# A change to a kernel

A Trainium2 kernel in raw Bass for eight cores. Each change is traced through the code before it is run; then its result is given, and at the end why.

## The inputs

From the reference program:

~~~python
kernel_name = 'mk_decoder_preln_d1_seqx_r8_2d7449'
~~~

The reference program's inputs, by name, type and shape, before any split over the cores:

~~~text
x: float32 [2, 256, 512]
ctx_4096: float32 [2, 512, 512]
L0_attn_norm_w: float32 [512]
L0_attn_in_proj_w: float32 [18560, 512]
L0_attn_conv_w: float32 [10240, 4]
L0_attn_conv_b: float32 [10240]
L0_attn_dt_bias: float32 [128]
L0_attn_A_log: float32 [128]
L0_attn_Dp: float32 [128]
L0_attn_gnorm_w: float32 [8192]
L0_attn_out_proj_w: float32 [512, 8192]
L0_xattn_x1_scale: float32 [1]
L0_xattn_x1_zp: float32 [1]
L0_xattn_x2_scale: float32 [1]
L0_xattn_x2_zp: float32 [1]
L0_ffn_W_up: float32 [512, 512]
L0_ffn_gate_w: float32 [4, 512]
L0_ffn_expert_bias: float32 [4]
L0_ffn_lora_A: float32 [4, 8, 512]
L0_ffn_lora_B: float32 [4, 512, 8]
~~~

## The kernel

This version passes the check below. Parts that the changes do not touch are left out, as marked.

~~~python
from contextlib import ExitStack
import numpy as np
import concourse.bass as bass
from concourse import mybir
P = 128
D_MODEL = 512
HALF = D_MODEL // 2
KT = D_MODEL // P
SEQS, SEQ = 2, 256
CORES = 8
OWN = SEQS * SEQ // CORES
WIN = SEQ
HIST = WIN - OWN
# ... lines 14 to 20 stand in the diff
HB = 8
HD = 64
DUO = 4 * HD
# ... lines 24 to 28 left out
QRAW = 5
TAPS = 4
CONVS = 2 + PAIRS
# ... lines 32 to 46 left out
class Steps:
    def __init__(self, sem, names):
        self.sem, self.names, self.made = sem, list(names), 0
    def did(self, ins, name):
        assert self.names[self.made] == name, (self.names[self.made], name)
        self.made += 1
# ... lines 53 to 60 stand in the diff
        top = [(nc.sbuf_base + 63) // 64 * 64]
        def put(name, shape, dt=F32, at=top):
            size = int(np.prod(shape[1:])) * (2 if dt == BF16 else 4)
            t = nc.alloc_sbuf_tensor_at(name, shape, dt, offset=at[0])
            at[0] += (size + 31) // 32 * 32
            return t
        ident = put("ident", [P, P])
        ident_bf = put("ident_bf", [P, P], BF16)
        pair = put("pair", [P, P])
        upper = put("upper", [P, P])
# ... lines 71 to 82 stand in the diff
        stats = put("stats", [P, 2, 6])
        mv = put("mv", [P, 2, 2])
        var_e = put("var_e", [P, 1])
        rstd_t = put("rstd_t", [P, 1])
        warm = put("warm", [P, 2])
# ... lines 88 to 92 left out
        dt_h = put("dt_h", [P, WIN])
        acs_h = put("acs_h", [P, WIN])
        f_tab = put("f_tab", [P, GROUPS, DUOS, 2, 4])
        acs_col = put("acs_col", [P, GROUPS, HB])
        dt_col = put("dt_col", [P, GROUPS, HB])
        eacs_col = put("eacs_col", [P, GROUPS, HB])
        early = [top[0]]
        xt = put("xt", [P, 2, D_MODEL])
# ... lines 101 to 110 stand in the diff
        fsrc = put("fsrc", [P, P + HIST])
        colsrc = put("colsrc", [P, 3, 2, OWN])
        ctx_raw = put("ctx_raw", [P, KT, D_MODEL], at=early)
        wup = put("wup", [P, KT, D_MODEL], at=early)
        acc = put("acc", [OWN, D_MODEL], at=early)
# ... lines 116 to 122 stand in the diff
        wo_raw = put("wo_raw", [P, QRAW, 2, D_MODEL])
        w_hi = put("w_hi", [P, WRING, D_MODEL], F32R)
# ... lines 125 to 171 left out
        assert top[0] <= nc.sbuf_usable_end, (top[0], nc.sbuf_usable_end)
        def bank(name):
            return stack.enter_context(nc.psum_tensor(name, [P, 512], F32))
# ... lines 175 to 185 stand in the diff
        gate_in = [sem(f"gate_in{i}") for i in range(QRAW)]
        wo_in = [sem(f"wo_in{i}") for i in range(QRAW)]
# ... lines 188 to 192 left out
        pool_pre = Steps(sem("pool_pre"), (
            "half", "zero_ident", "zero_ident_bf", "zero_pair", "ones_upper", "one_row", "ones_f0", "ones_f1",
            "zero_osum", "ident", "ident_bf", "pair0", "pair1", "pair2", "upper", "causal0", "causal1",
            "scale0", "scale1", "rstd", "residual"))
# ... lines 197 to 207 stand in the diff
        proj_made = sem("proj_made")
        tapped = sem("tapped")
# ... lines 210 to 251 left out
        def has(g):
            return 0 <= g < GROUPS
# ... lines 254 to 275 left out
        def _(sp):
            def load_bc(g):
                past(sp, proj_made, slot(g - 2, -1) + 1)
                sp.dma_start(bc_raw[:, g % 2], w_bc[g]).then_inc(bc_in[g % 2], 16)
            def load_hid(g, half):
                m = 2 * g + half
                before, part = divmod(m - HRAW, 2)
# ... lines 283 to 290 stand in the diff
                first = 0 if g == 0 else 4 * g + QRAW - 4
                for n in range(first, min(4 * (g + 1) + QRAW - 4, 4 * GROUPS)):
                    past(sp, out_made, n - QRAW + 1)
                    sp.dma_start(wo_raw[:, n % QRAW], w_out[n]).then_inc(wo_in[n % QRAW], 16)
            def load_rows(g):
                past(sp, diff_made, g - 1)
# ... lines 297 to 311 stand in the diff
            sp.dma_start(acs_rows.rearrange("b h t -> (b h) t"), acs_h[:, HIST:WIN]).then_inc(rows_out, 16)
            sp.wait_ge(rows_out, 16)
            load_rows(0)
            load_rows(1)
            for g in range(1, GROUPS + 1):
                if has(g):
                    load_gate(g)
# ... lines 319 to 326 left out
                if g == 1:
                    sp.wait_ge(*pool_pre.until("residual"))
                    sp.dma_start(ctx_raw[:], ctx_in).then_inc(ctx_loaded, 16)
                if g == 4:
                    for dst, src in ((wup, w_up), (wz, w_z), (lb, lora_b)):
                        sp.dma_start(dst[:], src).then_inc(ffn_in, 16)
            sp.wait_ge(*vec_tail.until("res"))
            for b in range(2):
                sp.dma_start(out[:, b * HALF:(b + 1) * HALF], res[b * OWN:(b + 1) * OWN]).then_inc(stored, 16)
            sp.wait_ge(stored, 32)
        @block.gpsimd
        def _(pool):
# ... lines 339 to 346 left out
            pool.wait_ge(*pool_pre.until("zero_osum"))
# ... lines 348 to 350 left out
            for n, base in enumerate((0, OWN, -OWN)):
                pool_pre.did(nc.gpsimd.affine_select(out=pair[:], in_=pair[:], compare_op=ALU.not_equal, fill=1.0,
                                                     base=base, pattern=[[-1, P]], channel_multiplier=1), f"pair{n}")
                pool.wait_ge(*pool_pre.until(f"pair{n}"))
            pool_pre.did(nc.gpsimd.affine_select(out=upper[:], in_=upper[:], compare_op=ALU.is_ge, fill=0.0, base=0,
                                                 pattern=[[1, P]], channel_multiplier=-1), "upper")
            pool.wait_ge(*pool_pre.until("upper"))
            for b in range(2):
                own = slice(b * OWN, (b + 1) * OWN)
                pool_pre.did(nc.gpsimd.tensor_copy(causal[own, :], upper[own, own]), f"causal{b}")
                pool.wait_ge(*pool_pre.until(f"causal{b}"))
            for b in range(2):
                pool.wait_ge(*vec_pre.until(f"ms{b}"))
                pool_pre.did(nc.gpsimd.tensor_tensor(rms[:, b:b + 1], ms_e[:, b:b + 1], half_f[:, 0:1], ALU.pow),
                             f"scale{b}")
            pool.wait_ge(*vec_pre.until("var"))
            pool_pre.did(nc.gpsimd.tensor_tensor(rstd_t[:], var_e[:], half_f[:, 0:1], ALU.pow), "rstd")
            def low_parts(k):
                for n in tiles_of(k):
                    pool.wait_ge(w_hi_made, n + 1)
                    nc.gpsimd.tensor_tensor(w_lo[:, n % WRING, :], raw_of(n)[0], w_hi[:, n % WRING, :].bitcast(F32),
# ... lines 372 to 378 stand in the diff
                                        acs_col[:, g, :].unsqueeze(2).to_broadcast([P, HB, OWN]), ALU.subtract
                                        ).then_inc(diff_made, 1)
# ... lines 381 to 383 left out
                nc.gpsimd.tensor_tensor(skip[:], pair[:, 0:OWN].unsqueeze(1).to_broadcast([P, HB, OWN]),
                                        d_all[:, g, :].unsqueeze(2).to_broadcast([P, HB, OWN]), ALU.mult
# ... lines 386 to 390 left out
            def skip_mixed(g):
                pool.wait_ge(dt_mixed, g + 1)
                pool.wait_ge(skip_made, g + 1)
                nc.gpsimd.tensor_tensor(mix[:], mix[:], skip[:], ALU.add).then_inc(mix_made, 1)
# ... lines 395 to 398 left out
            def residual():
# ... lines 400 to 403 left out
                pool.wait_ge(*pool_pre.until("residual"))
            low_parts(0)
            low_parts(1)
            def step(g, i, k):
# ... lines 408 to 419 left out
                if i == (2 if g else 3) and has(g):
                    own_differences(g)
            slots(step)
            pool.wait_ge(rstd_made, GROUPS)
            for n in range(2):
                pool.wait_ge(*vec_tail.until(f"var{n}"))
                pool_tail.did(nc.gpsimd.tensor_tensor(rstd2[:, n:n + 1], var2[:, n:n + 1], half_f[0:OWN, 0:1], ALU.pow),
# ... lines 427 to 439 stand in the diff
                    act.wait_ge(loaded, count)
                    if n >= WRING:
# ... lines 442 to 449 stand in the diff
                                                 scale=nw[:, k:k + 1]), f"hf{k}")
            act.wait_ge(*act_pre.until("hf1"))
            for j in range(2):
                if j:
# ... lines 454 to 464 stand in the diff
                past(act, silu_made, k - 1)
                if k == 0:
                    act.wait_ge(*act_pre.until("conv_half"))
                parts = ((0, 0, 0, WIN), (1, WIN + OWN, WIN, OWN)) if i == 0 else tuple(
                    (2 * i + t, t * WIN, t * WIN, WIN) for t in range(2))
                for c, at, to, n in parts:
                    ins = nc.scalar.activation(cacc[:, k % 2, to:to + n], src[:, at:at + n], ACT.Identity,
                                               bias=conv_all[:, g, c, TAPS:TAPS + 1],
                                               scale=conv_all[:, g, c, TAPS - 1:TAPS])
# ... lines 474 to 483 left out
            def decay(g):
                act.wait_ge(diff_made, g + 1)
                nc.scalar.activation(dec[:], dec[:], ACT.Relu, scale=-1.0).then_inc(fall_made, 1)
                act.wait_ge(fall_made, g + 1)
                nc.scalar.activation(dec[:], dec[:], ACT.Exp, scale=-1.0).then_inc(decay_made, 1)
            def tanh_gate(g):
                act.wait_ge(gate_projected, KT * (g + 1))
                past(act, gate_made, g)
                nc.scalar.activation(thg[:], ps_g[:], ACT.Tanh, scale=0.5).then_inc(gate_tanh, 1)
            def squares(g):
                act.wait_ge(yg_made, g + 1)
                past(act, ss_summed, g)
                nc.scalar.activation(ysq[:], yg[:], ACT.Square, accum_out=ssq[:]).then_inc(ssq_made, 1)
            def context_scaled(k):
# ... lines 498 to 500 left out
                nc.scalar.activation(ctx_raw[:, k], ctx_raw[:, k], ACT.Relu, scale=inv[:, 1:2], bias=cst[:, 3:4]
                                     ).then_inc(ctx_scaled, 1)
            def context_levels(k):
                act.wait_ge(ctx_rounded, k + 1)
                nc.scalar.activation(lvl2[:, k], ctx_raw[:, k], ACT.Identity, bias=unround[:, 0:1]
# ... lines 506 to 514 stand in the diff
                                                 bias=acs_h[:, HIST - 1:HIST]), "fex")
                own = acs_h[:, HIST:WIN].unsqueeze(1).to_broadcast([P, 2, OWN])
                act_pre.did(nc.scalar.activation(colsrc[:, 0], own, ACT.Copy), "acs_twice")
                act_pre.did(nc.scalar.activation(colsrc[:, 2], own, ACT.Exp), "eacs_twice")
# ... lines 519 to 528 stand in the diff
                        act.dma_start(d_all[b * OWN:(b + 1) * OWN], d_tab[b:b + 1].to_broadcast([OWN, GROUPS, HB])
                                      ).then_inc(late_tabs_in, 16)
                if k:
                    high_parts(k + 2)
                if i == 2 and has(g):
# ... lines 534 to 540 left out
                if has(g):
                    tanh_conv(i, k)
                if i == (4 if g == LAST else 3) and has(g):
                    tanh_gate(g)
                if i == 3 and has(g) and g:
                    decay(g)
                if k == SLOTS:
# ... lines 548 to 553 stand in the diff
            act.wait_ge(*vec_tail.until("aff2"))
            act_tail.did(nc.scalar.activation(n_t[:], ps_p[0][0:OWN, :], ACT.Identity, scale=aff[:, 0:1],
                                              bias=aff[:, 1:2]), "affine")
            act.wait_ge(*pe_tail.until("lvl1_turned"))
            act_tail.did(nc.scalar.copy(lvl1_t[:].rearrange("d k t -> d (k t)"),
# ... lines 559 to 562 left out
        def _(pe):
# ... lines 564 to 567 left out
            def keep_warm(bank, n):
                for _ in range(n):
                    nc.tensor.matmul(bank[:, 0:P], ident_bf[:], ident_bf[:], start=True, stop=True)
            pe.wait_ge(*pool_pre.until("ident_bf"))
            keep_warm(ps_g, FIRST_WARM_UP)
            pe.wait_ge(*pool_pre.until("ident"))
# ... lines 574 to 580 left out
            def project_split(dst, n):
                pe.wait_ge(w_lo_made, n + 1)
                for k in range(KT):
                    if n == 0:
                        pe.wait_ge(*act_pre.until(f"hhi{k // 2}"))
# ... lines 586 to 589 left out
            def project(g, i, k):
                dst = ps_p[k % 2]
                past(pe, silu_made, k - 1)
                if i == 0:
                    project_split(dst[:, 0:WIN], TILES * g)
                    pe.wait_ge(bc_in[g % 2], 16 * (g // 2 + 1))
                    for kk in range(KT):
                        ins = nc.tensor.matmul(dst[:, WIN:WIN + P], bc_raw[:, g % 2, 1, kk * P:(kk + 1) * P],
                                               h_f[:, kk, P:WIN], start=(kk == 0), stop=(kk == KT - 1))
                else:
                    for t, n in enumerate(tiles_of(k)):
# ... lines 601 to 606 stand in the diff
                for k in range(KT):
                    ins = nc.tensor.matmul(ps_o[:, 0:WIN], wdt[:, k * P:(k + 1) * P], h_f[:, k, :],
                                           start=(k == 0), stop=(k == KT - 1))
                pe_pre.did(ins, "dt")
            def turn_tables():
                pe.wait_ge(*vec_pre.until("f1"))
                pe.wait_ge(*act_pre.until("eacs_twice"))
# ... lines 614 to 622 stand in the diff
                past(pe, hcf_made, DUOS * (g - 1) + 3)
                pe.wait_ge(silu_made, slot(g, -1) + 1)
                dst = ps_t[BC % 2]
                for t in range(2):
                    nc.tensor.matmul(dst[:, t * OWN:(t + 1) * OWN], b_t[:, t * P:(t + 1) * P], c_t[:, g % 2, :],
# ... lines 628 to 632 left out
            def turn_duo(g, d, at):
# ... lines 634 to 645 left out
                for c in range(2):
                    for t in range(2):
                        ins = nc.tensor.transpose(ps_t[at % 2][:, (2 * c + t) * P:(2 * c + t + 1) * P],
                                                  hid[:, k % 2, t, c * P:(c + 1) * P], ident[:])
                ins.then_inc(turned, 1)
            def from_old(g, duos=(0, 1)):
# ... lines 652 to 657 stand in the diff
                    for b, part in enumerate(rows):
                        dst = ps_s[b * OWN:(b + 1) * OWN, at].rearrange("i (d c) -> i d c", c=DUO)
                        ins = nc.tensor.matmul(dst, cb_old[part, t, :],
# ... lines 661 to 664 left out
            def among_own(g, heads=range(HB)):
# ... lines 666 to 668 left out
                for h in heads:
                    for b in range(2):
                        own = slice(b * OWN, (b + 1) * OWN)
# ... lines 672 to 676 left out
            def project_gate(g):
                past(pe, gate_made, g)
                for k in range(KT):
                    n = KT * g + k
                    pe.wait_ge(gate_in[n % QRAW], 16 * (n // QRAW + 1))
                    for b in range(2):
                        ins = nc.tensor.matmul(ps_g[b * OWN:(b + 1) * OWN, :], h_f[:, k, HIST:WIN],
                                               gate_raw[:, n % QRAW, b * BLOCK:(b + 1) * BLOCK],
                                               start=(k == 0), stop=(k == KT - 1))
                    ins.then_inc(gate_projected, 1)
            def turn_y(g):
                pe.wait_ge(yg_made, g + 1)
                pe.wait_ge(hcf_made, DUOS * (g + 1) + (1 if has(g + 1) else 0))
# ... lines 690 to 692 left out
            def sum_squares(g):
                pe.wait_ge(ssq_made, g + 1)
                pe.wait_ge(ysum_made, g + 1)
                nc.tensor.matmul(ps_d[:, 0:1], pair[:], ssq[:], start=True, stop=True).then_inc(ss_summed, 1)
            def project_out(g, parts=range(4)):
                pe.wait_ge(yt_kept, g + 1)
                past(pe, out_added, g)
                for s in parts:
                    n = 4 * g + s
                    pe.wait_ge(wo_in[n % QRAW], 16 * (n // QRAW + 1))
# ... lines 703 to 713 left out
            def step(g, i, k):
# ... lines 715 to 719 left out
                if i == 0:
# ... lines 721 to 727 left out
                    if has(c):
                        turn_duo(c, 3, DUO3)
                if i == 1:
                    if has(c):
                        from_old(c, (1,) if c == LAST else (0, 1))
# ... lines 733 to 738 stand in the diff
                        keep_warm(ps_p[0], WARM_UP // 4)
                    if g == 0:
                        products_bc(g)
# ... lines 742 to 748 stand in the diff
                        turn_tables()
                    if has(g):
                        turn_duo(g, 1, DUO1)
                    if has(c):
                        turn_y(c)
                    if c == LAST:
                        keep_warm(ps_p[0], WARM_UP // 4)
# ... lines 756 to 766 left out
            pe.wait_ge(out_added, GROUPS)
# ... lines 768 to 811 left out
        def _(dve):
            def after(steps, name):
                dve.wait_ge(*steps.until(name))
            for b in range(2):
                dve.wait_ge(x_in[b], 16)
# ... lines 817 to 820 left out
                vec_pre.did(nc.vector.tensor_scalar(ms_e[:, b:b + 1], mv[:, b, 1:2], 1.0 + EPS, EPS * EPS, ALU.mult,
                                                    ALU.add), f"ms{b}")
            vec_pre.did(nc.vector.tensor_scalar_add(var_e[:], mv[:, 1, 1:2], EPS), "var")
            for b in range(2):
                after(pool_pre, f"scale{b}")
                vec_pre.did(nc.vector.tensor_scalar(hs[:, b, :], xt[:, b, :], mv[:, b, 0:1], rms[:, b:b + 1],
                                                    ALU.subtract, ALU.mult), f"hs{b}")
# ... lines 828 to 834 stand in the diff
                                                    nw[:, k:k + 1], None, ALU.mult), f"hf{k}")
            for j in range(2):
                after(act_pre, f"hhi{j}")
                kk = slice(2 * j, 2 * j + 2)
                vec_pre.did(nc.vector.tensor_tensor(h_lo[:, kk, :], h_f[:, kk, :], h_hi[:, kk, :].bitcast(F32),
                                                    ALU.subtract), f"hlo{j}")
            def conv(g, i, k):
                dve.wait_ge(tapped, k + 1)
                src = ps_p[k % 2]
                for j in range(1, TAPS):
                    for t in range(2):
# ... lines 846 to 848 left out
                        if i == 0 and t == 1:
                            dst = cacc[:, k % 2, WIN:WIN + OWN]
                            seen = src[:, WIN + OWN - j:WIN + P - j]
                        else:
                            dst = cacc[:, k % 2, t * WIN + j:(t + 1) * WIN]
                            seen = src[:, t * WIN:(t + 1) * WIN - j]
                        nc.vector.scalar_tensor_tensor(
                            out=dst, in0=seen, scalar=conv_all[:, g, c, TAPS - 1 - j:TAPS - j], in1=dst,
                            op0=ALU.mult, op1=ALU.add).then_inc(conved, 1)
# ... lines 858 to 893 left out
            def mix_cb(g):
                dve.wait_ge(decay_made, g + 1)
                dve.wait_ge(cb_made, g + 1)
                past(dve, ydiag_made, g)
                nc.vector.tensor_tensor(mix[:], dec[:], cb[:].unsqueeze(1).to_broadcast([P, HB, OWN]), ALU.mult
# ... lines 899 to 904 stand in the diff
                                        ).then_inc(yold_scaled, 1)
                dve.wait_ge(ydiag_made, g + 1)
                dve.wait_ge(yold_scaled, g + 1)
                nc.vector.tensor_tensor(y_sum[:], ps_d[:], y_old[:], ALU.add).then_inc(ysum_made, 1)
# ... lines 909 to 913 left out
            def keep_y(g):
# ... lines 915 to 918 left out
                nc.vector.tensor_tensor(
                    y_t[:].rearrange("c s b i -> c (s b) i"), ps_t[YT % 2][:].rearrange("c (s i) -> c s i", s=8),
                    gn_all[:, g, :].unsqueeze(2).to_broadcast([P, 8, OWN]), ALU.mult).then_inc(yt_kept, 1)
# ... lines 922 to 931 left out
            def add_out(g):
# ... lines 933 to 936 left out
                else:
                    after(pool_pre, "residual")
# ... lines 939 to 976 stand in the diff
                    vec_pre.did(nc.vector.tensor_tensor_scan(acs_h[:, t], one_row[:, 0:t.stop - t.start], ac_h[:, t],
                                                             0.0, ALU.mult, ALU.add), name)
            def factors():
                vec_pre.did(nc.vector.tensor_copy(colsrc[:, 1], dt_h[:, HIST:WIN].unsqueeze(1).to_broadcast(
                    [P, 2, OWN])), "dt_twice")
                after(act_pre, "fex")
                vec_pre.did(nc.vector.tensor_tensor(fsrc[:, 0:P], fex[:, 0:P], dt_h[:, 0:P], ALU.mult), "f0")
                after(pool_pre, "ones_f1")
                vec_pre.did(nc.vector.tensor_tensor(fsrc[:, P + OWN:P + 2 * OWN], fex[:, P:HIST], dt_h[:, P:HIST],
                                                    ALU.mult), "f1")
            def tables():
                after(pe_pre, "tables")
                turned_f = [ps_s[:, j * P:(j + 1) * P].rearrange("t (g d h) -> t g d h", d=DUOS, h=4) for j in range(3)]
                vec_pre.did(nc.vector.tensor_copy(f_tab[:, :, :, 0, :], turned_f[0]), "tab_f0")
                for b in range(2):
# ... lines 992 to 1005 stand in the diff
                scales.did(nc.vector.reciprocal(inv[:, 1:2], cst[:, 2:3]), "inv1")
                scales.did(nc.vector.tensor_scalar(shift[:, 0:1], cst[:, 1:2], -1.0, MID, ALU.mult, ALU.add), "shift0")
                scales.did(nc.vector.tensor_scalar(shift[:, 1:2], cst[:, 3:4], -1.0, MID, ALU.mult, ALU.add), "shift1")
# ... lines 1009 to 1029 left out
            def step(g, i, k):
# ... lines 1031 to 1037 left out
                if i == 4:
# ... lines 1039 to 1042 left out
                    elif has(g):
                        silu_gate(g)
                    if has(c) and c < LAST:
                        keep_y(c)
                    if g == LAST:
# ... lines 1048 to 1058 stand in the diff
                    if has(c):
                        keep_hid(c, 3, DUO3)
# ... lines 1061 to 1131 left out
            tail(nc.vector.tensor_reduce(lmax[:], hit[:], AX_X, ALU.max), "first")
# ... lines 1133 to 1142 left out
def kernel(**inputs):
# ... lines 1144 to 1151 left out
    w_hid = stationary(w[d_inner:2 * d_inner]).reshape(2 * GROUPS, 4, P, D_MODEL).transpose(0, 2, 1, 3)
    w_b = stationary(w[2 * d_inner:2 * d_inner + GROUPS * P])
    w_c = stationary(w[2 * d_inner + GROUPS * P:2 * d_inner + 2 * GROUPS * P])
    w_gate = w[:d_inner].reshape(GROUPS, GCH, KT, P).transpose(0, 2, 3, 1).reshape(GROUPS * KT, P, GCH)
    w_out = a["L0_attn_out_proj_w"].T.reshape(GROUPS, 2, 4, P, D_MODEL).transpose(0, 2, 3, 1, 4)
    conv = np.concatenate([a["L0_attn_conv_w"], a["L0_attn_conv_b"][:, None]], axis=1)
    hid_c = conv[:d_inner].reshape(GROUPS, PAIRS, P, TAPS + 1)
    bc_c = conv[d_inner:].reshape(2, GROUPS, 1, P, TAPS + 1)
    shared = {
        "w_hid": w_hid,
# ... lines 1162 to 1173 stand in the diff
            KT, P, NZ).transpose(1, 0, 2),
        "lora_b": a["L0_ffn_lora_B"].transpose(0, 2, 1).reshape(LORA, D_MODEL),
        "consts": np.concatenate([a["L0_xattn_x1_scale"], a["L0_xattn_x1_zp"], a["L0_xattn_x2_scale"],
                                  a["L0_xattn_x2_zp"], a["L0_ffn_expert_bias"]]).reshape(1, 8),
    }
    shared = {name: np.ascontiguousarray(value) for name, value in shared.items()}
    own_inputs = []
    for core in range(CORES):
        seq, part = divmod(core, SEQ // OWN)
        before = HIST - part * OWN
        window = np.zeros((WIN, D_MODEL), a["x"].dtype)
        window[before:] = a["x"][seq, :WIN - before]
        live = np.ones((1, WIN), np.float32)
# ... lines 1187 to 1194 stand in the diff
        value = own_inputs[0].get(name, shared.get(name))
        args.append(nc.dram_tensor("in_" + name, value.shape, F32, kind="ExternalInput").ap())
    acs_rows = nc.dram_tensor("acs_rows", (2 * GROUPS, HB, OWN), F32, kind="Internal").ap()
    out = nc.dram_tensor("out", (OWN, D_MODEL), F32, kind="ExternalOutput").ap()
    decoder_program(nc, *args, acs_rows, out)
# ... lines 1200 to 1202 left out
~~~

## The check

Each version is built for the chip and then run in the instruction-level simulator with its race detector on. The run must end, and the outputs must be finite and agree with the reference within bounds. A version can fail by a data race, a semaphore race, a deadlock, NaN or inf, wrong values, a read of memory that it has not written, or a refusal by the build. The simulator fills memory that was never written with NaN and refuses most reads of bytes that still belong to an earlier tile.

## Change 1, to the kernel above

~~~diff
--- before.py
+++ after.py
@@ -14,7 +14,8 @@
 GROUPS = 8
 LAST = GROUPS - 1
 WARM_UP = 44
-FIRST_WARM_UP = 56
+FIRST_WARM_UP = 40
+SECOND_WARM_UP = 12
 GCH = 1024
 PAIRS = GCH // P
 BLOCK = GCH // 2
@@ -53,8 +54,7 @@
         ins.then_inc(self.sem, 1)
     def until(self, name):
         return self.sem, self.names.index(name) + 1
-def decoder_program(nc, x_win, live_in, w_hid, w_bc, w_gate, w_dt, conv_tab, d_tab, gn_tab, nw_tab, dtb_tab,
-                    alog_tab, w_out, ctx_in, w_up, w_z, lora_b, consts, acs_rows, out):
+def decoder_program(nc, x_win, live_in, w_hid, w_bc, w_gate, w_dt, small_tab, d_tab, gn_tab, w_out, ctx_in, w_up, w_z, lora_b, consts, acs_rows, out):
     with ExitStack() as stack:
         def sem(name):
             return stack.enter_context(nc.semaphore(name))
@@ -71,12 +71,13 @@
         causal = put("causal", [P, OWN])
         half_f = put("half_f", [P, 2])
         one_row = put("one_row", [P, HIST])
-        nw = put("nw", [P, KT])
-        dtb = put("dtb", [P, 1])
-        alog = put("alog", [P, 1])
+        small = put("small", [P, KT + 2 + GROUPS * CONVS * (TAPS + 1)])
+        nw, dtb, alog = small[:, 0:KT], small[:, KT:KT + 1], small[:, KT + 1:KT + 2]
+        conv_flat = small[:, KT + 2:]
+        conv_all = conv_flat.rearrange("p (g c t) -> p g c t", g=GROUPS, c=CONVS)
+        exp_a = put("exp_a", [P, 1])
         neg_a = put("neg_a", [P, 1])
-        live = put("live", [P, WIN])
-        conv_all = put("conv_all", [P, GROUPS, CONVS, TAPS + 1])
+        live_row = put("live_row", [1, WIN])
         gn_all = put("gn_all", [P, GROUPS, PAIRS])
         d_all = put("d_all", [P, GROUPS, HB])
         cst = put("cst", [P, 8])
@@ -101,10 +102,8 @@
         ln = put("ln", [P, 2, D_MODEL])
         hs = put("hs", [P, 2, D_MODEL])
         wdt = put("wdt", [P, D_MODEL])
-        dtx = put("dtx", [P, WIN])
         dt_abs = put("dt_abs", [P, WIN])
-        ex = put("ex", [P, WIN])
-        zz = put("zz", [P, 2, WIN])
+        recip = put("recip", [P, WIN])
         poly = put("poly", [P, WIN])
         ac_h = put("ac_h", [P, WIN])
         fex = put("fex", [P, HIST])
@@ -116,7 +115,7 @@
         n_t = put("n_t", [OWN, D_MODEL], at=early)
         col = put("col", [OWN, D_MODEL], at=early)
         nrm = put("nrm", [OWN, D_MODEL], at=early)
-        assert early[0] <= top[0]
+        top[0] = max(top[0], early[0])
         bc_raw = put("bc_raw", [P, 2, 2, D_MODEL])
         hid_raw = put("hid_raw", [P, HRAW, 4, D_MODEL])
         gate_raw = put("gate_raw", [P, QRAW, GCH])
@@ -175,11 +174,12 @@
         ps_p = [bank("ps_p0"), bank("ps_p1")]
         ps_t = [bank("ps_t0"), bank("ps_t1")]
         ps_g, ps_s, ps_d, ps_o = bank("ps_g"), bank("ps_s"), bank("ps_d"), bank("ps_o")
+        dtx, live = ps_o[:, 0:WIN], ps_o[:, WIN:2 * WIN]
+        ex, zsq, z = ps_s[:, 0:WIN], ps_s[:, WIN:2 * WIN], ps_d[:, 0:WIN]
         x_in = [sem(f"x_in{b}") for b in range(2)]
-        nw_in = sem("nw_in")
-        conv_in = sem("conv_in")
+        small_in = sem("small_in")
+        live_row_in = sem("live_row_in")
         wdt_in = sem("wdt_in")
-        dt_tabs_in = sem("dt_tabs_in")
         late_tabs_in = sem("late_tabs_in")
         bc_in = [sem(f"bc_in{i}") for i in range(2)]
         hid_in = [sem(f"hid_in{i}") for i in range(HRAW)]
@@ -197,11 +197,11 @@
         vec_pre = Steps(sem("vec_pre"), (
             "stats0", "aggr0", "ms0", "stats1", "aggr1", "ms1", "var", "hs0", "hs1", "ln1",
             "hf2", "hf3", "hlo0", "hlo1",
-            "neg_a", "dtx", "ex2", "recip", "z", "zsq", "p13", "p11", "p9", "p7", "p5", "p3", "log1p", "softplus",
-            "dt", "ac", "acs_old", "acs_own", "dt_twice", "f0", "f1", "tab_f0", "tab_f1", "tab_f2",
-            "tab_c0", "tab_c1", "tab_c2", "tab_c3", "tab_c4", "tab_c5"))
+            "ex2", "recip", "z", "p11", "p9", "p7", "p5", "p3", "log1p", "softplus",
+            "dt", "ac", "acs_old", "acs_own", "dt_twice", "f0", "f1", "tab_f0", "tab_f1", "tab_f2"))
         act_pre = Steps(sem("act_pre"), (
-            "warm", "hf0", "hf1", "hhi0", "hhi1", "conv_half", "exp_a", "abs", "ex", "fex", "acs_twice", "eacs_twice"))
+            "warm", "conv_half", "exp_a", "neg_a", "hf0", "hf1", "hhi0", "hhi1", "abs", "ex", "dtx", "zsq", "p13",
+            "fex", "acs_twice", "eacs_twice", "tab_c0", "tab_c1", "tab_c2", "tab_c3", "tab_c4", "tab_c5"))
         pe_pre = Steps(sem("pe_pre"), ("turn_h0", "turn_h1", "dt", "tables"))
         w_hi_made = sem("w_hi_made")
         w_lo_made = sem("w_lo_made")
@@ -283,8 +283,10 @@
                 past(sp, w_lo_made, TILES * before + 1 + 4 * (part + 1))
                 sp.dma_start(hid_raw[:, m % HRAW], w_hid[m]).then_inc(hid_in[m % HRAW], 16)
             def load_gate(g):
-                first = 0 if g == 0 else KT * g + QRAW - KT
-                for n in range(first, min(KT * (g + 1) + QRAW - KT, KT * GROUPS)):
+                first = KT * g + QRAW - KT
+                gate_blocks(first, min(first + KT, KT * GROUPS))
+            def gate_blocks(first, end):
+                for n in range(first, end):
                     past(sp, gate_projected, n - QRAW + 1)
                     sp.dma_start(gate_raw[:, n % QRAW], w_gate[n]).then_inc(gate_in[n % QRAW], 16)
             def load_wo(g):
@@ -297,15 +299,15 @@
                 for b in range(2):
                     src = acs_rows[2 * g + b:2 * g + b + 1].to_broadcast([OWN, HB, OWN])
                     sp.dma_start(rows[b * OWN:(b + 1) * OWN, g % 2], src).then_inc(rows_in[g % 2], 16)
-            for b in range(2):
-                sp.dma_start(xt[:, b], x_win[b * P:(b + 1) * P]).then_inc(x_in[b], 16)
+            sp.dma_start(xt[:, 0], x_win[0:P]).then_inc(x_in[0], 16)
+            sp.dma_start(wdt[:], w_dt).then_inc(wdt_in, 16)
             load_bc(0)
-            sp.dma_start(wdt[:], w_dt).then_inc(wdt_in, 16)
             load_hid(0, 0)
+            gate_blocks(0, KT)
             load_hid(0, 1)
-            load_gate(0)
             load_bc(1)
             load_hid(1, 0)
+            gate_blocks(KT, QRAW)
             load_wo(0)
             load_hid(1, 1)
             sp.wait_ge(*vec_pre.until("acs_own"))
@@ -372,7 +374,7 @@
                                             ALU.subtract).then_inc(w_lo_made, 1)
             def own_differences(g):
                 if g == 0:
-                    pool.wait_ge(*vec_pre.until("tab_c5"))
+                    pool.wait_ge(*act_pre.until("tab_c5"))
                 pool.wait_ge(rows_in[g % 2], 32 * (g // 2 + 1))
                 past(pool, cb_mixed, g)
                 nc.gpsimd.tensor_tensor(dec[:], rows[:, g % 2],
@@ -427,13 +429,11 @@
                               f"rstd{n}")
         @block.scalar
         def _(act):
-            act.dma_start(nw[:], nw_tab).then_inc(nw_in, 16)
-            act.dma_start(live[:], live_in.to_broadcast([P, WIN])).then_inc(dt_tabs_in, 16)
+            act.dma_start(xt[:, 1], x_win[P:2 * P]).then_inc(x_in[1], 16)
+            act.dma_start(small[:], small_tab).then_inc(small_in, 16)
+            act.dma_start(live_row[:], live_in).then_inc(live_row_in, 16)
             act.wait_ge(*pool_pre.until("half"))
             act_pre.did(nc.scalar.activation(warm[:], half_f[:], ACT.Exp), "warm")
-            act.dma_start(conv_all[:], conv_tab).then_inc(conv_in, 16)
-            for dst, src in ((dtb, dtb_tab), (alog, alog_tab)):
-                act.dma_start(dst[:], src).then_inc(dt_tabs_in, 16)
             def high_parts(k):
                 for n in tiles_of(k):
                     raw, loaded, count = raw_of(n)
@@ -442,8 +442,11 @@
                         g, t = divmod(n - WRING, TILES)
                         act.wait_ge(proj_made, slot(g, -1 if t == 0 else (t - 1) // 2) + 1)
                     nc.scalar.activation(w_hi[:, n % WRING, :], raw, ACT.Copy).then_inc(w_hi_made, 1)
-            high_parts(0)
-            act.wait_ge(nw_in, 16)
+            act.wait_ge(small_in, 16)
+            act_pre.did(nc.scalar.activation(conv_flat, conv_flat, ACT.Copy, scale=0.5), "conv_half")
+            act_pre.did(nc.scalar.activation(exp_a[:], alog, ACT.Exp), "exp_a")
+            act.wait_ge(*act_pre.until("exp_a"))
+            act_pre.did(nc.scalar.activation(neg_a[:], exp_a[:], ACT.Copy, scale=-1.0), "neg_a")
             act.wait_ge(*pe_pre.until("turn_h0"))
             for k in range(2):
                 act_pre.did(nc.scalar.activation(h_f[:, k, :], ps_t[0][:, k * WIN:(k + 1) * WIN], ACT.Copy,
@@ -454,11 +457,7 @@
                     act.wait_ge(*vec_pre.until("hf3"))
                 act_pre.did(nc.scalar.activation(h_hi[:, 2 * j:2 * j + 2, :], h_f[:, 2 * j:2 * j + 2, :], ACT.Copy),
                             f"hhi{j}")
-            high_parts(1)
-            act.wait_ge(conv_in, 16)
-            act_pre.did(nc.scalar.activation(conv_all[:], conv_all[:], ACT.Copy, scale=0.5), "conv_half")
-            act.wait_ge(dt_tabs_in, 16 * 3)
-            act_pre.did(nc.scalar.activation(neg_a[:], alog[:], ACT.Exp), "exp_a")
+            high_parts(0)
             def tap(g, i, k):
                 src = ps_p[k % 2]
                 act.wait_ge(proj_made, k + 1)
@@ -506,9 +505,25 @@
                                      ).then_inc(lvl2_made, 1)
             def step_sizes():
                 act.wait_ge(*pe_pre.until("dt"))
-                act_pre.did(nc.scalar.activation(dt_abs[:], ps_o[:, 0:WIN], ACT.Abs, bias=dtb[:, 0:1]), "abs")
+                act_pre.did(nc.scalar.activation(dt_abs[:], ps_o[:, 0:WIN], ACT.Abs, bias=dtb), "abs")
                 act.wait_ge(*act_pre.until("abs"))
-                act_pre.did(nc.scalar.activation(ex[:], dt_abs[:], ACT.Exp, scale=-1.0), "ex")
+                act_pre.did(nc.scalar.activation(ex, dt_abs[:], ACT.Exp, scale=-1.0), "ex")
+                high_parts(1)
+                act_pre.did(nc.scalar.activation(dtx, ps_o[:, 0:WIN], ACT.Relu, bias=dtb), "dtx")
+            def step_squares():
+                act.wait_ge(*vec_pre.until("z"))
+                act_pre.did(nc.scalar.activation(zsq, z, ACT.Square), "zsq")
+                act.wait_ge(*act_pre.until("zsq"))
+                act_pre.did(nc.scalar.activation(poly[:], zsq, ACT.Copy, scale=1.0 / 13), "p13")
+            def own_columns():
+                act.wait_ge(*pe_pre.until("tables"))
+                for j, (tab, src) in enumerate(((acs_col, ps_d[:, 0:P]), (dt_col, ps_d[:, P:2 * P]),
+                                                (eacs_col, ps_d[:, 2 * P:3 * P]))):
+                    for b in range(2):
+                        own = slice(b * OWN, (b + 1) * OWN)
+                        act_pre.did(nc.scalar.copy(
+                            tab[own], src[own, :].rearrange("t (g b h) -> t g b h", b=2, h=HB)[:, :, b, :]),
+                            f"tab_c{2 * j + b}")
             def factors():
                 act.wait_ge(*vec_pre.until("acs_own"))
                 act_pre.did(nc.scalar.activation(fex[:], acs_h[:, 0:HIST], ACT.Exp, scale=-1.0,
@@ -519,10 +534,11 @@
             def step(g, i, k):
                 if k == 0:
                     step_sizes()
-                    high_parts(2)
                 if has(g):
                     tap(g, i, k)
                 if k == 0:
+                    step_squares()
+                    high_parts(2)
                     for dst, src in ((gn_all, gn_tab), (cst, consts.to_broadcast([P, 8]))):
                         act.dma_start(dst[:], src).then_inc(late_tabs_in, 16)
                     for b in range(2):
@@ -548,6 +564,8 @@
                     decay(0)
                 if k == 2:
                     factors()
+                if k == 3:
+                    own_columns()
             slots(step)
             act.wait_ge(*vec_tail.until("stats0"))
             act_tail.did(nc.scalar.copy(acc[:], ps_p[0][0:OWN, :]), "acc")
@@ -601,6 +619,10 @@
                         ins = project_split(dst[:, t * WIN:(t + 1) * WIN], n)
                 ins.then_inc(proj_made, 1)
             def project_steps():
+                keep_warm(ps_g, SECOND_WARM_UP)
+                pe.wait_ge(live_row_in, 16)
+                pe.wait_ge(*pool_pre.until("one_row"))
+                nc.tensor.matmul(live, one_row[0:1, 0:P], live_row[:], start=True, stop=True)
                 pe.wait_ge(wdt_in, 16)
                 pe.wait_ge(*act_pre.until("hf1"))
                 pe.wait_ge(*vec_pre.until("hf3"))
@@ -614,9 +636,8 @@
                 nc.tensor.transpose(ps_s[:, 0:P], fsrc[:, 0:P], ident[:])
                 nc.tensor.transpose(ps_s[:, P:2 * P], fsrc[:, P:2 * P], ident[:])
                 nc.tensor.transpose(ps_s[:, 2 * P:3 * P], fsrc[:, P + OWN:2 * P + OWN], ident[:])
-                nc.tensor.transpose(ps_s[:, 3 * P:4 * P], colsrc[:, 0].rearrange("h b t -> h (b t)"), ident[:])
-                for j in (1, 2):
-                    ins = nc.tensor.transpose(ps_d[:, (j - 1) * P:j * P], colsrc[:, j].rearrange("h b t -> h (b t)"),
+                for j in range(3):
+                    ins = nc.tensor.transpose(ps_d[:, j * P:(j + 1) * P], colsrc[:, j].rearrange("h b t -> h (b t)"),
                                               ident[:])
                 pe_pre.did(ins, "tables")
             def products_bc(g):
@@ -652,6 +673,8 @@
                 pe.wait_ge(cb_old_made, g + 1)
                 pe.wait_ge(hcf_made, DUOS * g + 2 + duos[-1] + 1)
                 past(pe, yold_scaled, g)
+                if g == 0:
+                    pe.wait_ge(*act_pre.until("tab_c5"))
                 n = len(duos) * DUO
                 at = slice(duos[0] * DUO, duos[0] * DUO + n)
                 for t, rows in ((0, (slice(0, P),) * 2), (1, (slice(OWN, P), slice(0, OWN)))):
@@ -733,6 +756,8 @@
                         among_own(c, range(HB // 2, HB) if c == LAST else range(HB))
                     if has(g) and g:
                         products_bc(g)
+                if k == 1:
+                    project_gate(g)
                 if i == 2:
                     if c == LAST:
                         column_sums()
@@ -742,7 +767,7 @@
                     elif has(g):
                         turn_duo(g, 0, DUO0)
                 if i == 3:
-                    if has(g):
+                    if has(g) and g:
                         project_gate(g)
                     if g == 0:
                         turn_duo(g, 0, DUO0)
@@ -828,7 +853,7 @@
             after(pool_pre, "rstd")
             vec_pre.did(nc.vector.tensor_scalar(ln[OWN:P, 1, :], xt[OWN:P, 1, :], mv[OWN:P, 1, 0:1], rstd_t[OWN:P, :],
                                                 ALU.subtract, ALU.mult), "ln1")
-            dve.wait_ge(nw_in, 16)
+            dve.wait_ge(small_in, 16)
             after(pe_pre, "turn_h1")
             for k in (2, 3):
                 vec_pre.did(nc.vector.tensor_scalar(h_f[:, k, :], ps_t[1][:, (k - 2) * WIN:(k - 1) * WIN],
@@ -899,6 +924,8 @@
                                         ).then_inc(cb_mixed, 1)
             def outputs(g):
                 dve.wait_ge(yold_made, g + 1)
+                if g == 0:
+                    after(act_pre, "tab_c5")
                 nc.vector.tensor_tensor(y_old[:].rearrange("i (h p) -> i h p", h=HB),
                                         ps_s[:].rearrange("i (h p) -> i h p", h=HB),
                                         eacs_col[:, g, :].unsqueeze(2).to_broadcast([P, HB, HD]), ALU.mult
@@ -939,38 +966,30 @@
                 nc.vector.scalar_tensor_tensor(out=osum[:], in0=ps_o[:], scalar=rstd_g[:, 0:1], in1=osum[:],
                                                op0=ALU.mult, op1=ALU.add).then_inc(out_added, 1)
             def softplus_start():
-                after(act_pre, "exp_a")
-                dve.wait_ge(dt_tabs_in, 16 * 3)
-                vec_pre.did(nc.vector.tensor_scalar_mul(neg_a[:], neg_a[:], -1.0), "neg_a")
-                after(act_pre, "abs")
-                vec_pre.did(nc.vector.tensor_scalar(dtx[:], ps_o[:, 0:WIN], dtb[:, 0:1], 0.0, ALU.add, ALU.max), "dtx")
                 after(act_pre, "ex")
-                vec_pre.did(nc.vector.tensor_scalar_add(poly[:], ex[:], 2.0), "ex2")
+                vec_pre.did(nc.vector.tensor_scalar_add(poly[:], ex, 2.0), "ex2")
                 after(vec_pre, "ex2")
-                vec_pre.did(nc.vector.reciprocal(zz[:, 1, :], poly[:]), "recip")
+                vec_pre.did(nc.vector.reciprocal(recip[:], poly[:]), "recip")
                 after(vec_pre, "recip")
-                vec_pre.did(nc.vector.tensor_tensor(zz[:, 0, :], ex[:], zz[:, 1, :], ALU.mult), "z")
-                after(vec_pre, "z")
-                vec_pre.did(nc.vector.tensor_tensor(zz[:, 1, :], zz[:, 0, :], zz[:, 0, :], ALU.mult), "zsq")
+                vec_pre.did(nc.vector.tensor_tensor(z, ex, recip[:], ALU.mult), "z")
             def softplus_log():
-                after(vec_pre, "zsq")
-                vec_pre.did(nc.vector.tensor_scalar_mul(poly[:], zz[:, 1, :], 1.0 / 13), "p13")
-                last = "p13"
+                after(act_pre, "p13")
                 for c in (11, 9, 7, 5, 3):
-                    after(vec_pre, last)
-                    last = f"p{c}"
-                    vec_pre.did(nc.vector.scalar_tensor_tensor(out=poly[:], in0=poly[:], scalar=1.0 / c,
-                                                               in1=zz[:, 1, :], op0=ALU.add, op1=ALU.mult), last)
-                after(vec_pre, last)
-                vec_pre.did(nc.vector.scalar_tensor_tensor(out=poly[:], in0=poly[:], scalar=1.0, in1=zz[:, 0, :],
+                    vec_pre.did(nc.vector.scalar_tensor_tensor(out=poly[:], in0=poly[:], scalar=1.0 / c, in1=zsq,
+                                                               op0=ALU.add, op1=ALU.mult), f"p{c}")
+                    after(vec_pre, f"p{c}")
+                vec_pre.did(nc.vector.scalar_tensor_tensor(out=poly[:], in0=poly[:], scalar=1.0, in1=z,
                                                            op0=ALU.add, op1=ALU.mult), "log1p")
-            def softplus_end():
+            def softplus_dt():
                 after(vec_pre, "log1p")
-                vec_pre.did(nc.vector.scalar_tensor_tensor(out=dt_h[:], in0=poly[:], scalar=2.0, in1=dtx[:],
+                after(act_pre, "dtx")
+                vec_pre.did(nc.vector.scalar_tensor_tensor(out=dt_h[:], in0=poly[:], scalar=2.0, in1=dtx,
                                                            op0=ALU.mult, op1=ALU.add), "softplus")
                 after(vec_pre, "softplus")
-                vec_pre.did(nc.vector.tensor_tensor(dt_h[:], dt_h[:], live[:], ALU.mult), "dt")
+                vec_pre.did(nc.vector.tensor_tensor(dt_h[:], dt_h[:], live, ALU.mult), "dt")
+            def softplus_sums():
                 after(vec_pre, "dt")
+                after(act_pre, "neg_a")
                 vec_pre.did(nc.vector.tensor_scalar(ac_h[:], dt_h[:], neg_a[:, 0:1], None, ALU.mult), "ac")
                 after(vec_pre, "ac")
                 for t, name in ((slice(0, HIST), "acs_old"), (slice(HIST, WIN), "acs_own")):
@@ -992,14 +1011,7 @@
                     duos = slice(2 * b, 2 * b + 2)
                     vec_pre.did(nc.vector.tensor_copy(f_tab[:, :, duos, 1, :], turned_f[1 + b][:, :, duos, :]),
                                 f"tab_f{b + 1}")
-                for j, (tab, src) in enumerate(((acs_col, ps_s[:, 3 * P:4 * P]), (dt_col, ps_d[:, 0:P]),
-                                                (eacs_col, ps_d[:, P:2 * P]))):
-                    for b in range(2):
-                        own = slice(b * OWN, (b + 1) * OWN)
-                        vec_pre.did(nc.vector.tensor_copy(
-                            tab[own], src[own, :].rearrange("t (g b h) -> t g b h", b=2, h=HB)[:, :, b, :]),
-                            f"tab_c{2 * j + b}")
-                after(vec_pre, "tab_c5")
+                after(vec_pre, "tab_f2")
             def quant_scales():
                 dve.wait_ge(late_tabs_in, 16 * 4)
                 scales.did(nc.vector.reciprocal(inv[:, 0:1], cst[:, 0:1]), "inv0")
@@ -1048,11 +1060,13 @@
                         keep_squares(c)
                 if has(g):
                     conv(g, i, k)
+                if k == 0:
+                    softplus_log()
                 if k == 1:
-                    softplus_log()
+                    softplus_dt()
                 if k == 2:
+                    softplus_sums()
                     keep_cb(g)
-                    softplus_end()
                 if i == 0:
                     if has(g - 2) and g - 2 != LAST - 1:
                         keep_squares(g - 2)
@@ -1162,12 +1176,11 @@
         "w_bc": np.stack([w_b, w_c], axis=2),
         "w_gate": w_gate,
         "w_dt": stationary(w[2 * d_inner + 2 * GROUPS * P:])[0],
-        "conv_tab": np.concatenate([bc_c[0], bc_c[1], hid_c], axis=1).transpose(2, 0, 1, 3),
+        "small_tab": np.concatenate([
+            a["L0_attn_norm_w"].reshape(KT, P).T, a["L0_attn_dt_bias"].reshape(P, 1), a["L0_attn_A_log"].reshape(P, 1),
+            np.concatenate([bc_c[0], bc_c[1], hid_c], axis=1).transpose(2, 0, 1, 3).reshape(P, -1)], axis=1),
         "d_tab": a["L0_attn_Dp"].reshape(GROUPS, 2, HB).transpose(1, 0, 2),
         "gn_tab": a["L0_attn_gnorm_w"].reshape(GROUPS, 2, 4, P).transpose(3, 0, 2, 1).reshape(P, GROUPS, PAIRS),
-        "nw_tab": a["L0_attn_norm_w"].reshape(KT, P).T,
-        "dtb_tab": a["L0_attn_dt_bias"].reshape(P, 1),
-        "alog_tab": a["L0_attn_A_log"].reshape(P, 1),
         "w_out": w_out.reshape(4 * GROUPS, P, 2, D_MODEL),
         "w_up": a["L0_ffn_W_up"].T.reshape(KT, P, D_MODEL).transpose(1, 0, 2),
         "w_z": np.concatenate([a["L0_ffn_lora_A"].reshape(LORA, D_MODEL), a["L0_ffn_gate_w"]]).T.reshape(
@@ -1187,8 +1200,8 @@
         live[:, :before] = 0.0
         ctx = np.ascontiguousarray(a["ctx_4096"][seq].reshape(KT, P, D_MODEL).transpose(1, 0, 2))
         own_inputs.append({"x_win": window, "live": live, "ctx": ctx})
-    order = ("x_win", "live", "w_hid", "w_bc", "w_gate", "w_dt", "conv_tab", "d_tab", "gn_tab", "nw_tab", "dtb_tab",
-             "alog_tab", "w_out", "ctx", "w_up", "w_z", "lora_b", "consts")
+    order = ("x_win", "live", "w_hid", "w_bc", "w_gate", "w_dt", "small_tab", "d_tab", "gn_tab", "w_out",
+             "ctx", "w_up", "w_z", "lora_b", "consts")
     nc = bacc.Bacc("TRN2", target_bir_lowering=False, num_devices=1)
     args = []
     for name in order:
~~~

### Trace

1. The diff, hunk by hunk.
- Constants: FIRST_WARM_UP 56 to 40, new SECOND_WARM_UP 12.
- Signature: conv_tab, nw_tab, dtb_tab, alog_tab merge into small_tab.
- SBUF: `small` [P, 4+2+8·CONVS·5] with views nw, dtb, alog, conv_flat, conv_all; new exp_a, live_row [1, WIN], recip; dtx, ex, zz, live leave SBUF.
- `top[0] = max(top[0], early[0])` replaces an assert.
- PSUM views: dtx and live in ps_o, ex and zsq in ps_s, z in ps_d.
- Semaphores: small_in and live_row_in replace nw_in, conv_in, dt_tabs_in.
- Step lists of vec_pre and act_pre change.
- SP: load order, gate_blocks. Pool: tab_c5 now from act_pre.
- ACT: loads, conv_half, neg_a, high_parts order, step_sizes, step_squares, own_columns.
- PE: live matmul, three transposes into ps_d, a wait in from_old, project_gate(0) at k == 1.
- DVE: softplus split, outputs(0) wait. Host: small_tab.

2. Step names against `did` order. ACT: warm, conv_half, exp_a, neg_a, hf0, hf1, hhi0, hhi1, then abs, ex, dtx (step_sizes at k=0), zsq, p13 (step_squares), fex, acs_twice, eacs_twice (k=2), tab_c0..5 (k=3). It matches the list. DVE: ex2, recip, z, then p11..p3, log1p at k=0, softplus, dt at k=1, ac, acs_old, acs_own at k=2, dt_twice, f0, f1, tab_f0..2. This matches too. The call sites of softplus_start, factors and tables on DVE are left out.

3. Does ACT hold a removed step name? `after(act_pre, "exp_a")` is gone; ac waits `neg_a`. conv_half is still awaited in tap at k == 0. conv_all is in-place scaled through conv_flat, after `act.wait_ge(small_in, 16)`. DVE's conv reads conv_all after `tapped`, which follows conv_half. nw and dtb lie at columns 0 to 4, outside conv_flat. ACT reads nw after small_in; DVE also waits small_in. Closed.

4. small's shape. The host concatenates [P,4], [P,1], [P,1], [P, G·C·5]. The old conv table was transposed to (P, G, C, 5), whose flat form is (g c t), the same rearrange. Views of a tensor handle slice into APs, so `nw[:, k:k + 1]` remains legal. bc_c[0] is [G,1,P,5], unchanged. Does A_log reshape to [P,1]? It did before. Closed.

5. neg_a: exp_a waits itself before the Copy with scale −1, and DVE waits neg_a before ac. The old form wrote neg_a twice. Closed by `after(act_pre, "neg_a")`.

6. `live`: ps_o columns 256 to 511, written by `nc.tensor.matmul(live, one_row[0:1, 0:P], live_row[:], start=True, stop=True)`. K=1, M=128, N=256, fp32: out[p,t] = 1·live_row[t]. Operands both start at partition 0. one_row is [P, HIST] with HIST = 192, so 0:128 fits; `one_row` is a pool_pre name and is awaited. live_row waits 16. Then dt's matmuls with start=True write ps_o[:, 0:256], the same bank. first_mm clears the bits of the whole bank, not the data; live's data stays, since nothing accumulates there. The dt group's later matmuls accumulate on columns whose bits it set itself. Closed. Ready before DVE reads: dt reads `live` after `ex`, which follows pe_pre "dt", and PE completes in order.

7. ps_o collisions. ACT reads ps_o for abs, then writes dtx over ps_o[:, 0:256] in place: `activation(dtx, ps_o[:, 0:WIN], Relu, bias=dtb)`. abs reads the same bytes earlier on ACT; `act.wait_ge(*act_pre.until("abs"))` closes that. In-place elementwise is safe. DVE reads of ps_o come at softplus, after `after(act_pre, "dtx")`. Next ps_o user is project_out(0), whose `past(out_added, 0)` waits nothing, but it waits yt_kept ≥ 1, DVE work well after dt. dtx is gone by then. Closed by DVE program order.

8. ps_s and ps_d during softplus. ACT writes ex in ps_s[:, 0:256]; DVE's ex2 reads after "ex". DVE's z writes ps_d reading ex (PSUM) and recip (SBUF): one PSUM input, allowed. ACT's zsq reads ps_d z after "z" and writes ps_s 256:512; z was DVE's last ps_s read, and it is complete. p13 reads zsq into poly (SBUF) after "zsq"; recip's read of poly was before z. DVE p11..p3: in0 poly, in1 zsq: one PSUM input. log1p: in1 z in ps_d. softplus: dtx in ps_o. dt: live in ps_o. Each instruction has at most one PSUM input. p11 waits p13; the loop waits each c before the next, including before log1p. Closed.

9. Deadlock at k=0? ACT order: step_sizes (abs, ex, high_parts(1), dtx), tap(0) waits proj_made 1, then step_squares waits z. DVE: softplus_start needs ex; then conv(0) needs `tapped` ≥ 1, then softplus_log needs p13. ACT's tap precedes step_squares, and z must precede conv or come otherwise: if softplus_start ran after softplus_log the step list would fail, so it is before. PE's project(0) needs w_hi, made by high_parts(0), now after hhi1 on ACT. Before PE reaches project it needs hf1 and hf3, among others. hhi1 needs hf3 by DVE, which needs turn_h1 from PE. No cycle. high_parts(1) waits hid_in for tile loads; load_hid(0,0) and (0,1) carry only the `past` guard, which is negative at first. If the tiles of slot 1 reach past WRING, high_parts waits proj_made for the slot of tile n−WRING, and PE's project(0) needs only slot 0 parts... WRING's value is left out; the passing code had high_parts(1) ahead of step_sizes and tap(0), so its waits could not depend on step_sizes. high_parts(2) formerly preceded tap(0); it now follows step_squares.

10. Does Pool's low_parts keep pace? low_parts(0), low_parts(1) run before slots; they wait w_hi_made. Pool's later waits follow. PE slot 1 needs low_parts(1): available after high_parts(1). No cycle.

11. high_parts(2) after step_squares: step_squares waits z, which needs only ex. PE's slot 2 project needs high_parts(2); nothing ACT waits before it needs slot 2. Closed.

12. SP order. gate_blocks(0, KT) loads 0..3, then (4, 5) as QRAW=5; load_gate(1) starts at 4+1=5 up to 9. Last: g=7 gives 29 to min(33, 32)=32. All 32 are covered. load_gate(1) n=5 waits gate_projected ≥ 1, met by project_gate(0).

13. project_gate(0) at PE k == 1: waits gate_in only, `past(gate_made, 0)` nothing; writes ps_g. Prior ps_g use: keep_warm by PE. h_f needed: hf1 and hf3 were awaited in project_steps. ACT's tanh_gate(0) reads after gate_projected 4. `if k == 1` fires once; the later call has `and g`. Does slot k=1 lie in g=0? GROUPS slots are several per group, so yes. keep_warm in project_steps writes ps_g before it. SECOND_WARM_UP matmuls read only ident_bf. Closed.

14. turn_tables. ps_s now holds 3 transposes, columns 0 to 383, ps_d three at 0 to 383. They overwrite ex, zsq, z. PE waits vec_pre f1, after softplus and log1p on DVE, and eacs_twice, after p13 on ACT. Closed. `ps_d` and `ps_s` were also free of earlier group work? products_bc uses ps_t. Is any other PE writer of ps_d or ps_s possible at k = 0 to 2? sum_squares and among_own come later.

15. own_columns on ACT at k=3 reads ps_d after "tables" while DVE reads ps_s: different banks. ACT reads 64-partition slices from PSUM into tab[own]; sources and outputs start at 0 or 64. The old acs_col source was ps_s and is now ps_d, so no bank is shared.

16. Overwriting ps_s and ps_d. from_old(0) writes ps_s: needs DVE tab_f reads complete. hcf_made or cb_old_made depends on `tables` on DVE, which ends with `after(vec_pre, "tab_f2")`. The added tab_c5 wait is ACT's. among_own(0) writes ps_d after ACT's reads: does it wait? It needs mix made from dec, where own_differences(0) waits `act_pre.until("tab_c5")`; decay, mix_cb and mix_made follow, so the mix it multiplies is later than tab_c5. Closed, although lines 666 to 668 are left out.

17. Users of the tab columns. Pool reads acs_col after tab_c5. outputs reads eacs_col after tab_c5. dt_col is read in a left-out Pool mix (`dt_mixed`), which follows mix_cb: decay_made needs diff_made ≥ 1, hence tab_c5. Closed transitively.

18. Can the tab_c5 waits deadlock? ACT's own_columns at k=3 needs PE's tables, issued under `if i == 2`/3 region before `turn_duo(g, 1, DUO1)`, and follows ACT's tap(3) and tanh work. At k=3, i=3 ACT does tanh_gate(0) and perhaps context; `decay(0)` sits before at some left-out condition. If decay(0) ran at k ≤ 3 before own_columns it would wait diff_made 1, needing tab_c5: a cycle. The printed condition `if i == 3 and has(g) and g` excludes g=0, and the left-out line belongs after `if k == SLOTS:`, consistent with k equal to one group's slots, i.e. 5 since i runs to 4. So decay(0) comes at k=5. Pool's own_differences(0) at i=3 blocks later Pool low_parts until ACT's k=3 work; ACT at k=3 waits proj_made 4, whose low parts Pool issued earlier, running ahead by low_parts(0), (1). The old wait on tab_c5 had the same place, with DVE conv(3) needing ACT's tap.
PE turn_tables at k=3 needs f1 (DVE after k=2 sums) and eacs_twice (ACT k=2): both precede.

19. acs_own on DVE moves ahead of `keep_cb(0)`; it loosens SP's wait. keep_cb needs PE's products_bc(0), which precedes turn_tables.

20. SBUF space. Removed: dtx 1 KiB, ex 1 KiB, zz 2 KiB, live 1 KiB per partition; added: recip 1 KiB, live_row 1 KiB. The early overlay may pass top, handled by max. The net change falls. With `early` smaller, does an overlay spill onto bc_raw? max prevents it. Overlay timing: ctx_raw (8 KiB from early start) covers xt 4 KiB and ln 4 KiB; wup reaches hs and wdt; col and nrm sit over later buffers or past them, used only at the tail. ctx_raw waits "residual" before its load; unchanged. Wup loads at g == 4, after all pre work.

21. x_in[1] now on ACT's queue, its own semaphore, 16 each; xt is fresh. live_in is a [1, WIN] DRAM row into [1, WIN] SBUF, legal.

22. Weighing. No printed fault remains. The riskiest new access is ACT's in-bank reuse, dtx over ps_o beside `live`, and the late ps_d reads by own_columns; these are closed by `after(act_pre, "dtx")` and `pool.wait_ge(*act_pre.until("tab_c5"))`. Residual doubt lies in left-out call sites. The forecast is a pass.

Verdict before the run: it passes the check (chance of passing: 77 in 100).

### Result

The version passed the check. It also gave the right result on a Trainium2 chip.

## Why change 1 passed

A near version failed with a data race:

~~~text
PsumBankConflict: PSUM bank conflict (core 0): Activation READ(ps_s) and the earlier DVE READ(ps_s) both use PSUM bank 5, partitions 0-31, and nothing orders them: the earlier instruction is DVE instruction #69 and engine Activation is only synchronized with DVE instructions through #66.
Prior Instruction I-3432 : DVE TensorCopy out=[dt.float32@f_tab_75_set+20:[[256, 128], [32, 8], [8, 2], [1, 4]]] in=[dt.float32@ps_s_set+264:[[512, 128], [16, 8], [1, 8]]]  update:S[vec_pre]++1
Current Instruction I-735 : ACT TensorCopy wait:S[pe_pre]>=4 out=[dt.float32@acs_col_76_set:[[64, 64], [1, 64]]] in=[dt.float32@ps_s_set+384:[[512, 64], [16, 8], [1, 8]]]  update:S[act_pre]++1
~~~

From that version to this one:

~~~diff
--- before.py
+++ after.py
@@ -518,6 +518,6 @@
             def own_columns():
                 act.wait_ge(*pe_pre.until("tables"))
-                for j, (tab, src) in enumerate(((acs_col, ps_s[:, 3 * P:4 * P]), (dt_col, ps_d[:, 0:P]),
-                                                (eacs_col, ps_d[:, P:2 * P]))):
+                for j, (tab, src) in enumerate(((acs_col, ps_d[:, 0:P]), (dt_col, ps_d[:, P:2 * P]),
+                                                (eacs_col, ps_d[:, 2 * P:3 * P]))):
                     for b in range(2):
                         own = slice(b * OWN, (b + 1) * OWN)
@@ -637,7 +637,6 @@
                 nc.tensor.transpose(ps_s[:, P:2 * P], fsrc[:, P:2 * P], ident[:])
                 nc.tensor.transpose(ps_s[:, 2 * P:3 * P], fsrc[:, P + OWN:2 * P + OWN], ident[:])
-                nc.tensor.transpose(ps_s[:, 3 * P:4 * P], colsrc[:, 0].rearrange("h b t -> h (b t)"), ident[:])
-                for j in (1, 2):
-                    ins = nc.tensor.transpose(ps_d[:, (j - 1) * P:j * P], colsrc[:, j].rearrange("h b t -> h (b t)"),
+                for j in range(3):
+                    ins = nc.tensor.transpose(ps_d[:, j * P:(j + 1) * P], colsrc[:, j].rearrange("h b t -> h (b t)"),
                                               ident[:])
                 pe_pre.did(ins, "tables")
~~~

The weakest place is the table copy-out. It is now shared by two engines: DVE fills `f_tab` from `ps_s`, while ACT's `own_columns` fills `acs_col`, `dt_col` and `eacs_col`. Both start after `pe_pre` "tables", and neither waits for the other. That is safe only because they read different banks. `for j in range(3)` puts all three `colsrc` transposes in `ps_d[:, j * P:(j + 1) * P]`, and `own_columns` reads `ps_d` alone.

The near version kept the `colsrc[:, 0]` transpose in `ps_s[:, 3 * P:4 * P]`. ACT's copy into `acs_col` (I-735) then read the bank that DVE's copy into `f_tab` (I-3432) had read. The columns are disjoint, but the message names bank 5, partitions 0-31, and says nothing orders the pair. The PSUM skill page gives the rule: two engines may not access one bank and quadrant at once, read against read included. In the kernel before the change, DVE made both copies in its own order.

The next writer of `ps_s` and the readers of the tables also wait. `from_old(0)`, which overwrites `ps_s`, waits `hcf_made` and `act_pre.until("tab_c5")`. `outputs(0)` waits "tab_c5" before reading `eacs_col`, and Pool's `own_differences(0)` does so before reading `acs_col`. What would happen without these waits was not run.

The trace in hindsight. The forecast was right. Step 15 decided it: "The old acs_col source was ps_s and is now ps_d, so no bank is shared." The near version's run shows the conflict that this avoids. Step 22 names the late `ps_d` reads among the riskiest but closes them with Pool's tab_c5 wait; that wait guards what comes afterwards, not the overlap with DVE's copies, which the separate bank closes.

Step 18 errs in one detail: it calls the line under `if k == SLOTS:` left out, but the diff prints it as context, `decay(0)`, so the condition that step 18 infers can be read there. Steps 2, 9, 16, 17 and 18 rested partly on left-out lines: the DVE call sites, WRING, lines 666 to 668, `dt_mixed` and the value of `SLOTS`. The pass settles for the simulator the cycles doubted in steps 9 and 18, and the chip run also gave the right result.

To carry over. When part of a PSUM copy-out moves from DVE to ACT and both wait on the same PE step, check that the two engines' sources lie in different banks or quadrants; disjoint columns of one bank do not make two reads safe.
